# A change to a kernel

A Trainium2 kernel in raw Bass. Each change is traced through the code before it is run; then its result is given, and at the end why.

## The inputs

From the reference program:

~~~python
kernel_name = 'mk_metaformer_d1_conv_nchw256_r4_01f3b1'
~~~

The reference program's inputs, by name, type and shape:

~~~text
x: float32 [8, 64, 32, 32]
L0_conv_Wqkv: float32 [192, 64]
L0_conv_bqkv: float32 [192]
L0_conv_Wout: float32 [64, 64]
L0_conv_bout: float32 [64]
L0_ffn_Wr: float32 [64, 8]
L0_ffn_br: float32 [8]
L0_ffn_W1: float32 [8, 64, 128]
L0_ffn_b1: float32 [8, 128]
L0_ffn_W2: float32 [8, 128, 64]
L0_ffn_b2: float32 [8, 64]
L0_ffn_gamma: float32 [64]
L0_ffn_beta: float32 [64]
~~~

## The kernel

This version passes the check below. Parts that the changes do not touch are left out, as marked.

~~~python
from contextlib import ExitStack
import concourse.bass as bass
from concourse import mybir
from concourse.alu_op_type import AluOpType as ALU
F32 = mybir.dt.float32
F16 = mybir.dt.float16
BF16 = mybir.dt.bfloat16
U32 = mybir.dt.uint32
ACT = mybir.ActivationFunctionType
AX_X = mybir.AxisListType.X
P = 128
B, C, N = 8, 64, 1024
NP = B // 2
CH = N // P
G2 = 2 * CH
HALF = N // 2
HEADS = 8
D = C // HEADS
E, F = 8, 128
TOP = 2
RSQRT = 13.314428630185905
RS_A0, RS_A1, RS_A2, RS_A3 = -3.0727744284785232, 1.6324990948619877, 2.8033168883754556, 4.4108093219280375
CAPACITY = float(-(-(B * N * 5 // 4) // E))
EPS_C, EPS_T = 1e-6, 1e-5
S_U, S_W = 16.0, 64.0
# ... lines 26 to 38 left out
def build_program(nc, x_tok, x_cha, small, w12, consts, constb, out):
    with ExitStack() as ctx:
        def sb(name, shape, dt=F32):
            return ctx.enter_context(nc.sbuf_tensor(name, shape, dt))
        def sem(name):
            return ctx.enter_context(nc.semaphore(name))
# ... lines 45 to 47 left out
        w12_sb = sb("w12_sb", [P, E * F])
        XT = sb("XT", [P, NP, N])
        X = sb("X", [P, NP, N])
        T = sb("T", [P, NP, N])
        UT = sb("UT", [P, NP, CH, P + 2])
        U = sb("U", [P, NP, N])
        SQ = sb("SQ", [P, 2, N])
        UF = sb("UF", [P, NP, N])
        HI = sb("HI", [P, NP, N], F16)
        LO = sb("LO", [P, NP, N], F16)
# ... lines 58 to 64 stand in the diff
        w1hl = sb("w1hl", [P, E, 2, F], F16)
        w2c = sb("w2c", [P, E * C])
        b2c = sb("b2c", [P, E])
        bst = sb("bst", [P, NP, CH, 6])
        v1 = sb("v1", [P, NP * G2])
        rt1 = sb("rt1", [P, NP, G2])
        Gs = sb("Gs", [P, 2, 2 * (P + 2)])
        p1s = sb("p1s", [P, 2, 2, C])
# ... lines 73 to 82 left out
        RW = sb("RW", [P, 2, HALF])
        bst2 = sb("bst2", [P, NP, CH, 6])
        v2 = sb("v2", [P, NP * G2])
        nwt = sb("nwt", [P, 3, NP * G2])
# ... lines 87 to 114 stand in the diff
        c2 = sb("c2", [P, B])
        gtab = sb("gtab", [P, 1])
        mhalf = sb("mhalf", [P, 1])
        gc2 = sb("gc2", [P, 1])
        def w(name, p0=0, p1=P):
            a, b = OFF_W[name]
            return wsm[p0:p1, a:b]
        def cf(name, p0=0, p1=P):
            a, b = OFF_C[name]
            return cst[p0:p1, a:b]
# ... lines 125 to 127 left out
        def moments(i):
            src = small_bank[0][:, 0:HALF].rearrange("p (g r) -> p g r", r=32)
# ... lines 130 to 137 left out
        WQ, WK = slice(0, C), slice(C, 2 * C)
        pA = ctx.enter_context(nc.psum_tensor("pA", [P, N], F32))
        pB = ctx.enter_context(nc.psum_tensor("pB", [P, N], F32))
        pC = ctx.enter_context(nc.psum_tensor("pC", [P, N], F32))
        pS = ctx.enter_context(nc.psum_tensor("pS", [P, HALF], F32))
# ... lines 143 to 149 stand in the diff
        def pair_view(ap):
            return ap.rearrange("p (l c) -> p l c", l=2)
        ps_g = [q[:, 0:2 * G1] for q in small_bank]
        ps_p1 = [pair_view(q[:, 260:388]) for q in small_bank]
        ps_vb = [pair_view(q[:, 0:128]) for q in small_bank]
        ps_s = [pair_view(q[:, 128:256]) for q in small_bank]
        ps_aw = pB[:, 0:HALF]
        ps_b1, ps_mt, ps_cb = ps_p1, ps_vb, [q[:, 388:392] for q in small_bank]
# ... lines 158 to 172 stand in the diff
        s_xh = [[sem(f"s_xh{p}{h}") for h in range(2)] for p in range(2)]
        s_x = [sem(f"s_x{p}") for p in range(NP)]
        s_ut = [sem(f"s_ut{p}") for p in range(NP)]
# ... lines 176 to 184 stand in the diff
        def split3(engine, link, b, n, src, done):
            to = slice(b, b + n)
            link(engine.tensor_copy(R3[:, to, 0, :], src))
            engine.tensor_tensor(rd[:, to, :], src, R3[:, to, 0, :], ALU.subtract)
            link(engine.tensor_tensor(R3[:, to, 1, :], src, R3[:, to, 0, :], ALU.subtract))
            engine.tensor_tensor(R3[:, to, 2, :], rd[:, to, :], R3[:, to, 1, :], ALU.subtract).then_inc(done, 1)
        def add_residual(engine, queue, p, h):
# ... lines 192 to 194 left out
            engine.tensor_tensor(OUT[:, p, cols], V[:, p, cols], T[:, p, cols], ALU.add).then_inc(s_fin[2 * p + h], 1)
        def scale1(engine, queue, p):
            queue.wait_ge(s["pow1"], p // 2 + 1)
            for j0 in (0, CH // 2):
                j1 = j0 + CH // 2
                engine.tensor_tensor(
# ... lines 201 to 203 left out
                    .broadcast_to([P, CH // 2, 2, C]), ALU.mult).then_inc(s_ut[p], 1)
        @block.sync
        def _(sp):
            for p in range(2):
                sp.dma_start(XT[:, p, 0:HALF], x_tok[:, p, 0:HALF]).then_inc(s_xh[p][0], 16)
            sp.dma_start(wsm[:, :], small).then_inc(s_wsm, 16)
            for p in range(2, NP):
                sp.dma_start(XT[:, p, :], x_tok[:, p, :]).then_inc(s_xt[p], 16)
            for p in range(NP):
                for b in range(2):
                    for h in range(2):
                        sp.dma_start(X[h * C:(h + 1) * C, p, b * HALF:(b + 1) * HALF],
# ... lines 216 to 223 stand in the diff
            for p in range(1, NP):
                for half, src, done in ((0, HI, s["hi"]), (1, LO, s["lo"])):
# ... lines 226 to 232 stand in the diff
                        sp.dma_start(ST[half * C:(half + 1) * C, 2 * p:2 * p + 2, h * HALF:(h + 1) * HALF],
                                     src[h * C:(h + 1) * C, p, :].rearrange("c (b n) -> c b n", b=2)
                                     ).then_inc(s_st[p + 1], 16)
            for p in range(NP):
                for b in range(2):
                    if (p, b) == (NP - 1, 1):
                        for i in range(2):
                            sp.wait_ge(s_fin[2 * p + b], i + 1)
# ... lines 241 to 244 left out
                    sp.wait_ge(s_fin[2 * p + b], 1)
# ... lines 246 to 251 left out
        def _(act):
# ... lines 253 to 263 left out
            def evac_u(p):
                act.wait_ge(s["tb"], p + 1)
                nc.scalar.copy(U[:, p, :], ut[:, :]).then_inc(s["u"], 1)
            def softmax_exp(g):
                act.wait_ge(s["sms"], g + 1)
                for l in range(2):
                    last = nc.scalar.activation(Ex[:, g, l, :], sm[:, g, l, :], ACT.Exp, bias=nmx[:, g, l:l + 1],
                                                accum_out=ssum[:, g, 0, l:l + 1])
                last.then_inc(s["exs"], 1)
            def evac_b1(g):
                act.wait_ge(s["b1"], g + 1)
                nc.scalar.copy(B1s[:, g, :, :], ps_b1[g]).then_inc(s["b1s"], 1)
            def evac_mt(g):
                act.wait_ge(s["mt"], g + 1)
                nc.scalar.copy(MTs[:, 2 * g:2 * g + 2, :], ps_mt[g]).then_inc(s["mts"], 1)
            def split_w1(h):
# ... lines 280 to 287 stand in the diff
                    act.wait_ge(s["sc"], p - 1)
                nc.scalar.copy(SR[:, p % 2, :], ps_st[p][:, 0:2 * P]).then_inc(s["sr"], 1)
            def square_means():
                act.wait_ge(s["sc"], 2)
                nc.scalar.activation(msq[:, :].rearrange("p (g h) -> p g h", h=2), moments(0),
                                     ACT.Square).then_inc(s["msq"], 1)
            def square_t(p, b):
                act.wait_ge(s["t"], 2 * p + b + 1)
                cols = slice(b * HALF, (b + 1) * HALF)
                nc.scalar.activation(UF[:, p, cols], T[:, p, cols], ACT.Square).then_inc(s["sq2"], 1)
            def round_hi(p, b):
                act.wait_ge(s_uf[2 * p + b], 1)
# ... lines 300 to 336 left out
            nc.scalar.activation(UF[:, NP - 1, 0:HALF], cv[NP - 1][0], ACT.Identity,
                                 bias=cbs[:, B - 2:B - 1]).then_inc(s["cvb"], 1)
            evac_scores(1)
# ... lines 340 to 370 stand in the diff
                cols = slice(b * HALF, (b + 1) * HALF)
                nc.scalar.activation(SQ[:, 1, cols], y_ps[:, cols], ACT.Square,
                                     bias=c2[:, B - 2 + b:B - 1 + b]).then_inc(s["sq3"], 1)
            def evac_rows_last(b):
                act.wait_ge(s["row3"], NP + b)
                act.wait_ge(s["mom3"], NP - 2)
                nc.scalar.copy(RW[:, 1, b * P:(b + 1) * P], ps_last[b]).then_inc(s["rw3"], 1)
            def evac_z_last():
                act.wait_ge(s["gc"], 1)
                nc.scalar.activation(ZS[:, NP - 1, HALF:N], y_ps[:, HALF:N], ACT.Identity, bias=gc2[:, :],
                                     scale=w("gamma")).then_inc(s["zs"], 1)
# ... lines 382 to 386 left out
            def gelu(step, i):
                bias = gelu_bias(*unit(step, i))
# ... lines 389 to 391 left out
                nc.scalar.activation(H[:, step % 2, i, :], h_ps[i][:, :], ACT.Gelu, bias=bias,
                                     scale=1.0 / (S_U * S_W)).then_inc(s["gelu"], 1)
            def square_z(p):
                act.wait_ge(s["mm2"], TOP * (p + 1))
# ... lines 396 to 398 left out
                for n, b in enumerate((1, 0)):
                    if n:
                        act.wait_ge(s["zs"], 2 * p + 1)
                    cols = slice(b * HALF, (b + 1) * HALF)
                    nc.scalar.activation(SQ[:, p % 2, cols], y_ps[:, cols], ACT.Square,
                                         bias=c2[:, 2 * p + b:2 * p + b + 1]).then_inc(s["sq3"], 1)
            def evac_rows3(p):
                act.wait_ge(s["row3"], p + 1)
                if p >= 2:
# ... lines 408 to 414 stand in the diff
            gelu(1, 1)
            round_hi(1, 1)
            for b in range(2):
# ... lines 418 to 448 left out
        def _(pool):
            count = [0]
            def link(ins):
                count[0] += 1
                ins.then_inc(s["pool"], 1)
                pool.wait_ge(s["pool"], count[0])
            nc.gpsimd.memset(wz[:, :], 1.0).then_inc(s["wz"], 1)
            nc.gpsimd.memset(UT[:, :, :, 0:P + 2:P + 1], 1.0).then_inc(s["ones"], 1)
            nc.gpsimd.memset(bvbd[:, :], 0.0).then_inc(s["bvz"], 1)
            def low(p, b):
                if p == NP - 1:
                    pool.wait_ge(s["hi3"], b + 1)
                else:
                    pool.wait_ge(s["hi"], 2 * p + b + 1)
# ... lines 463 to 485 stand in the diff
                if p >= 2:
                    pool.wait_ge(s["mm2"], TOP * (p - 1))
                for k in range(TOP):
                    for b in range(2):
                        nc.gpsimd.tensor_tensor(w2g[:, p % 2, b, k, :], w2c[:, bass.ds(experts[k][b] * C, C)],
                                                wk[:, 2 * p + b, k:k + 1].broadcast_to([P, C]),
                                                ALU.mult).then_inc(s["g2"], 1)
            def root_last(b):
                pool.wait_ge(s["mh"], 1)
                pool.wait_ge(s["red3"], NP + b)
                cols = slice(b * G2 // 2, (b + 1) * G2 // 2)
                nc.gpsimd.tensor_tensor(r3[:, NP - 1, cols], v3[:, NP - 1, cols],
                                        mhalf[:, 0:1].broadcast_to([P, G2 // 2]), ALU.pow).then_inc(s["pow3"], 1)
# ... lines 499 to 505 stand in the diff
            pool.wait_ge(s["iota"], E)
            for h in range(2):
                nc.gpsimd.memset(wrbd[h * C:(h + 1) * C, 2 * E + h:2 * E + h + 1], C ** -0.5).then_inc(s["wrz"], 1)
                nc.gpsimd.memset(sqbd[h * C:(h + 1) * C, 2 * E + 2 + h:2 * E + 3 + h], 1.0).then_inc(s["wrz"], 1)
                pool.wait_ge(s["wrz"], 2 * h + 2)
            pool.wait_ge(s_ut[0], 2)
# ... lines 512 to 539 stand in the diff
            low(1, 0)
            gather_w2(1, experts)
            low(2, 0)
            low(2, 1)
# ... lines 544 to 562 left out
        def _(dve):
            count = [0]
            def link(ins, between=None):
                count[0] += 1
                ins.then_inc(s["dve"], 1)
                if between:
                    between()
                dve.wait_ge(s["dve"], count[0])
# ... lines 571 to 614 left out
                nc.vector.tensor_reduce(nmx[:, g, :], sm[:, g, :, :], AX_X, ALU.max, negate=True).then_inc(s["sms"], 1)
# ... lines 616 to 633 left out
            def turned_stats(p, b):
# ... lines 635 to 638 left out
                last.then_inc(s["bt"], 1)
            def squared_stats():
                dve.wait_ge(s["sc"], 2)
                dve.wait_ge(s["msq"], 1)
                nc.vector.tensor_tensor(square_sums(bst2, 0, 2), moments(1), msq[:, :].rearrange("p (g h) -> p g h", h=2),
                                        ALU.subtract).then_inc(s["bt"], 1)
            def rstd2():
                dve.wait_ge(s["bt"], NP + 1)
                dve.wait_ge(s["pow1"], NP // 2)
# ... lines 648 to 669 stand in the diff
                for j in range(CH):
                    last = token_stats(p, j)
            link(last)
# ... lines 673 to 693 left out
            turned_stats(2, 0)
            turned_stats(2, 1)
            turned_stats(3, 0)
# ... lines 697 to 767 stand in the diff
                                               over_e(i8_view[:, k, :]), ALU.is_equal)
            link(last)
            for k in range(TOP):
                last = nc.vector.tensor_tensor(be(hb[:, k, :]), be(hot_view[:, k, :]),
                                               w("b1T").unsqueeze(1).broadcast_to([P, B, E]), ALU.mult)
            link(last)
            for k in range(TOP):
                nc.vector.reduce_sum(b1s[:, k, :], be(hb[:, k, :]), AX_X).then_inc(s["b1d"], 1)
            dve.wait_ge(s["wkd"], 1)
            dve.wait_ge(s["b1d"], TOP)
# ... lines 778 to 792 left out
            def evac_z(p):
                dve.wait_ge(s["mm2"], TOP * (p + 1))
                for b in range(2):
# ... lines 796 to 800 left out
                    nc.vector.tensor_scalar(ZS[:, p, cols], y_ps[:, cols], c2[:, i:i + 1], w("gamma"),
                                            ALU.add, ALU.mult).then_inc(s["zs"], 1)
            def rstd3(p):
                dve.wait_ge(s["mom3"], p + 1)
                pm = moments_of(pM)
                nc.vector.tensor_scalar(by_half(v3[:, p, :]), pm[:, 0], RSQRT, RSQRT * EPS_T, ALU.mult,
                                        ALU.add).then_inc(s["red3"], 1)
                dve.wait_ge(s["red3"], p + 1)
                if p == 0:
                    dve.wait_ge(s["pow2"], 1)
                else:
                    dve.wait_ge(s["pow3"], p)
# ... lines 813 to 821 stand in the diff
                nc.vector.tensor_tensor(V[:, p, cols], ZS[:, p, cols], rb3[p][h], ALU.mult).then_inc(s["vv"], 1)
            def evac_z_first():
                dve.wait_ge(s["sq3"], 2 * NP - 1)
                nc.vector.tensor_scalar(ZS[:, NP - 1, 0:HALF], y_ps[:, 0:HALF], c2[:, B - 2:B - 1], w("gamma"),
                                        ALU.add, ALU.mult).then_inc(s["zs"], 1)
            def variance_last(b):
                dve.wait_ge(s["mom3"], NP + b)
                nc.vector.tensor_scalar(v3[:, NP - 1, b * G2 // 2:(b + 1) * G2 // 2].rearrange("p (q r) -> p q r", r=2),
                                        ps_last[b].rearrange("p (q r) -> p q r", r=32)[:, :, 0:2], 1.0, EPS_T,
                                        ALU.mult, ALU.add).then_inc(s["red3"], 1)
# ... lines 832 to 863 left out
        def _(pe):
            mm = nc.tensor.matmul
            def half(ap, b):
                return ap[b * C:(b + 1) * C]
            def gram(p):
# ... lines 869 to 883 left out
                    last = nc.tensor.transpose(ut[:, j * P:(j + 1) * P], UT[:, p, j, 1:P + 1], cf("ident"))
# ... lines 885 to 943 left out
                    last = nc.tensor.transpose(tt[:, j * P:(j + 1) * P], T[:, p, j * P:(j + 1) * P], cf("ident"))
# ... lines 945 to 967 left out
            def turn_scores(p):
# ... lines 969 to 975 left out
                    last = nc.tensor.transpose(ps_sc[p // 2][:, at:at + P], SR[:, p % 2, b * P:(b + 1) * P], cf("ident"))
                last.then_inc(s["sc"], 1)
# ... lines 978 to 982 left out
            def moment_columns(bank, n, rw, done):
                for k in range(n):
                    last = nc.tensor.transpose(bank[:, k * P:(k + 1) * P], rw[:, k * P:(k + 1) * P], cf("ident"))
                last.then_inc(done, 1)
            def turn(dst, l):
                return nc.tensor.transpose(dst, R3[:, l, :, :].rearrange("p k g -> p (k g)"), cb("identb"))
            def spread(dst, j0, n, p):
# ... lines 990 to 1021 stand in the diff
                        i = 2 * (b * CH // 2 + k) + h
# ... lines 1023 to 1036 stand in the diff
                    pe.wait_ge(s["vv"], min(2 * p + h, 2 * NP - 4))
                spread(rb3[p][h], h * CH // 2, CH // 2, p).then_inc(s["rb3"], 1)
            def centre_w1():
# ... lines 1040 to 1051 stand in the diff
                    for h in range(2):
                        last = mm(ps_w2[h][:, e * C:(e + 1) * C], half(w12_sb[:, HALF + e * F:HALF + (e + 1) * F], h),
                                  half(cf("cend"), h)[:, 0:C], start=True, stop=True)
                if part:
                    last.then_inc(s["w2p"], 1)
            def warm_up(n):
                pe.wait_ge(s["wz"], 1)
# ... lines 1059 to 1061 left out
            pe.wait_ge(s_cst, 16)
            pe.wait_ge(s_wsm, 16)
# ... lines 1064 to 1099 left out
            squares(1)
            turn_t(3, 0)
            turn_scores(0)
            turn_t(3, 1)
# ... lines 1104 to 1140 stand in the diff
                                  src[h * C:(h + 1) * C, p, b * HALF:(b + 1) * HALF],
                                  start=(n == 0), stop=(n == 2))
                last.then_inc(s["mm1"], 1)
            def residual3(p, batches=(0, 1)):
# ... lines 1145 to 1147 left out
                for b in batches:
                    if p == 0:
                        pe.wait_ge(s_uf[4 + b], 1)
# ... lines 1151 to 1188 left out
            def columns_last(b):
                pe.wait_ge(s["rw3"], NP + b)
                nc.tensor.transpose(ps_last[b], RW[:, 1, b * P:(b + 1) * P], cf("ident")).then_inc(s["mom3"], 1)
# ... lines 1192 to 1194 left out
            def spread_last(b):
                pe.wait_ge(s["pow3"], NP + b)
                for k in range(CH // 2):
                    for h in range(2):
                        i = b * G2 // 2 + 2 * k + h
                        dst = rb3[NP - 1][0][:, k * P:(k + 1) * P] if b == 0 else rb_last[k // 2][:, k % 2 * P:(k % 2 + 1) * P]
                        last = mm(half(dst, h), r3[:, NP - 1, i:i + 1].broadcast_to([P, C]), cf("ident"),
# ... lines 1202 to 1209 stand in the diff
            up(1, 1)
            residual3(0, (1,))
            down(0, 1)
# ... lines 1213 to 1257 left out
def kernel(x, L0_conv_Wqkv, L0_conv_bqkv, L0_conv_Wout, L0_conv_bout, L0_ffn_Wr, L0_ffn_br, L0_ffn_W1, L0_ffn_b1,
# ... lines 1259 to 1286 left out
    zero = np.zeros((C, C), np.float32)
# ... lines 1288 to 1313 left out
~~~

## The check

Each version is built for the chip and then run in the instruction-level simulator with its race detector on. The run must end, and the outputs must be finite and agree with the reference within bounds. A version can fail by a data race, a semaphore race, a deadlock, NaN or inf, wrong values, a read of memory that it has not written, or a refusal by the build. The simulator fills memory that was never written with NaN and refuses most reads of bytes that still belong to an earlier tile. The race detector takes semaphore waits and drains, with what follows from them, as order. Queue order serves between TensorE's matmuls and transposes, except in the row-tile case below; on another engine it does not order a compute instruction's write after an earlier compute instruction's read, whatever the distance. It also counts as data races, when nothing orders them, two engines on one PSUM bank and 32-partition quadrant, reads included; two matmuls from different row tiles of one tiling mode into one bank and quadrant; and two Pool instructions in which different Q7 cores both read or both write the same 16 partitions, the cores being counted from each operand's start partition. A wait on an engine's compute instruction covers its earlier compute instructions. Most reads of SBUF or PSUM bytes last written under another tensor's name are refused, padding included.

## Change 1, to the kernel above

~~~diff
--- before.py
+++ after.py
@@ -58,7 +58,7 @@
         ST = sb("ST", [P, B, N], F16)
         H = sb("H", [P, 2, 2, N])
         ZS, V, OUT = U, XT, XT
-        w1f = SQ[:, 0, :]
+        w1f = SQ[:, 0, 0:HALF]
         wTc = sb("wTc", [P, 3 * C])
         wvc = sb("wvc", [P, C])
         bqs = sb("bqs", [P, 1])
@@ -87,28 +87,40 @@
         r2 = sb("r2", [P, NP, G2])
         v3 = sb("v3", [P, NP, G2])
         r3 = sb("r3", [P, NP, G2])
-        rd = sb("rd", [P, 2, G2])
-        R3 = sb("R3", [P, 2, 3, G2], BF16)
-        RR = sb("RR", [3 * G2, 2, P], BF16)
+        rd = sb("rd", [P, 3, G2])
+        R3 = sb("R3", [P, 3, 3, G2], BF16)
+        RR = sb("RR", [3 * G2, 3, P], BF16)
         sw = sb("sw", [P, NP * P])
         wrbd = sb("wrbd", [P, 32])
         sqbd = sb("sqbd", [P, 32])
         msq = sb("msq", [P, 2 * G2])
         SR = sb("SR", [P, 2, 2 * P])
-        brz = sb("brz", [P, B * E])
-        ssw = sb("ssw", [P, B * E])
-        ones_m = sb("ones_m", [P, P])
-        rout = sb("rout", [P, 4, B * E])
-        rx = sb("rx", [P, 2, (E + 1) * B])
-        rsm = sb("rsm", [P, 8, B])
-        m8 = sb("m8", [P, B, 8])
-        i8 = sb("i8", [P, B, 8], U32)
-        wk = sb("wk", [P, B, TOP])
+        cendS = sb("cendS", [P, P])
+        ones = sb("ones", [B, P])
+        s8 = sb("s8", [P, B])
+        lm = sb("lm", [P, B, E])
+        ls = sb("ls", [P, E])
+        nlm = sb("nlm", [B, 1])
+        ex = sb("ex", [B, E])
+        es = sb("es", [B, 1])
+        ri = sb("ri", [B, 1])
+        fe = sb("fe", [B, 2, E])
+        rout = sb("rout", [B, E])
+        ex2 = sb("ex2", [B, E])
+        es2 = sb("es2", [B, 1])
+        ri2 = sb("ri2", [B, 1])
+        m8 = sb("m8", [B, 8])
+        i8 = sb("i8", [B, 8], U32)
+        e01 = sb("e01", [B, TOP])
+        de = sb("de", [B, 1])
+        eu = sb("eu", [B, 1])
+        dn = sb("dn", [B, 1])
+        val = sb("val", [B, 2 * TOP])
+        mk = sb("mk", [B, B, 2 * TOP])
+        wk = sb("wk", [P, B, 2 * TOP])
         w1g = sb("w1g", [P, 2, TOP, 2, 2, F], F16)
         w2g = sb("w2g", [P, 2, 2, TOP, C])
         iota = sb("iota", [P, E])
-        i8f = sb("i8f", [P, TOP, B])
-        hot = sb("hot", [P, TOP, B * E])
         hb = sb("hb", [P, 3, B * E])
         b1s = sb("b1s", [P, TOP, B])
         wz = sb("wz", [P, HALF], BF16)
@@ -143,7 +155,7 @@
         pM = ctx.enter_context(nc.psum_tensor("pM", [P, HALF], F32))
         ut, tt = pA, pA
         cv = [[pC[:, 0:HALF], pC[:, HALF:N]], [pS[:, :], pB[:, HALF:N]]] * 2
-        rb = [[pB[:, HALF:N], pA[:, HALF:N]], [pS[:, :], pM[:, :]], [pC[:, 0:HALF], pC[:, HALF:N]], [pS[:, :], pM[:, :]]]
+        rb = [[pB[:, HALF:N], pB[:, 0:HALF]], [pS[:, :], pM[:, :]], [pC[:, 0:HALF], pC[:, HALF:N]], [pS[:, :], pM[:, :]]]
         h_ps, y_ps = [pA, pB], pC
         G1 = P + 2
         small_bank = [pS, pB]
@@ -158,15 +170,15 @@
         ps_w1 = [pC[:, HALF:N], pA[:, 0:HALF]]
         ps_w2 = [pC[:, 0:HALF // 2], pC[:, HALF:HALF + HALF // 2]]
         ps_st, ps_sc = [pM, pM, pM, pC], [pS, pB]
-        ps_rt2 = pA[0:3 * G2, 0:P].bitcast(BF16)
+        ps_rt2 = pS[0:3 * G2, 0:3 * P // 2].bitcast(BF16)
         ps_rt3 = [pS[0:3 * G2, 0:P // 2].bitcast(BF16)] * (NP - 1)
         rb3 = [[pS[:, :], pS[:, :]]] * (NP - 2) + [[pS[:, :], pB[:, HALF:N]], [pA[:, 0:HALF]]]
         rb_last = [pA[:, HALF:HALF + HALF // 2], pM[:, 0:HALF // 2]]
         ps_last = [pM[:, 0:P], pB[:, 0:P]]
         ps_i8, ps_hot, ps_hb = (pS[:, 0:TOP * B], pS[:, HALF // 4:HALF // 4 + TOP * B * E],
                                 pS[:, HALF // 2:HALF // 2 + 2 * B * E])
-        ps_lg = pM[:, 0:B * E]
-        px = [pB[:, i * B * E:(i + 1) * B * E] for i in range(3)]
+        ps_lq, ps_bc = pM[:, 2 * P:2 * P + B * E], pM[:, 3 * P:3 * P + 2 * TOP * B]
+        ps_lg, ps_load = [pM[0:B, 3 * P - (i + 1) * E:3 * P - i * E] for i in range(2)]
         s_cst, s_cstb, s_wsm, s_w1, s_w2 = sem("s_cst"), sem("s_cstb"), sem("s_wsm"), sem("s_w1"), sem("s_w2")
         s_uf = [sem(f"s_uf{i}") for i in range(B)]
         s_xt = [sem(f"s_xt{p}") for p in range(NP)]
@@ -176,9 +188,9 @@
         s_fin = [sem(f"s_fin{i}") for i in range(2 * NP)]
         s_st = [sem(f"s_st{p}") for p in range(NP + 1)]
         s_out = [sem(f"s_out{p}") for p in range(NP)]
-        names = ("ones wz iota onesm brz wrz wrd w1f wcp wcv bvz bvd gram gs tb u p1 p1s s_ps sms exs a_sb b1 b1s mt mts "
+        names = ("ones wz iota ones8 s8 cs zero wrz wrd w1f wcp wcv bvz bvd gram gs tb u p1 p1s s_ps sms exs a_sb b1 b1s mt mts "
                  "cbs conv t mh gc cvb t3 sq2 sqz msq st sr w1p w1h w1l w2p w2v pow1 tt bt sc red2 pow2 rb hi hi3 lo lo11 lg rexp1 rexp2 "
-                 "s2 rt2 rr2 ssw half_tanh rx1 rx2 rx3 wkd top w1g_first w1g "
+                 "s2 rt2 rr2 scs lq ls nlm ri load rout m8 rexp3 de mk bc lo01 w1l0 wkd top w1g "
                  "g2 b1d c2d mm1 gelu mm2 zs sq3 row3 rw3 mom3 red3 pow3 s3 rt3 rr3 rb3 vv tbeta dve pool").split()
         s = {n: sem("s_" + n) for n in names}
         block = ctx.enter_context(nc.Block())
@@ -216,8 +228,8 @@
                                      x_cha[b * C:(b + 1) * C, p, h * HALF:(h + 1) * HALF]).then_inc(s_x[p], 16)
             for b in range(2):
                 cols = slice(b * HALF, (b + 1) * HALF)
-                for half, src, done in ((0, HI, s["hi"]), (1, LO, s["lo"])):
-                    sp.wait_ge(done, b + 1)
+                for half, src, done in ((0, HI, s["hi"]), (1, LO, s["lo"] if b == 0 else s["lo01"])):
+                    sp.wait_ge(done, 1 if half else b + 1)
                     for h in range(2):
                         sp.dma_start(ST[half * C:(half + 1) * C, b, h * HALF:(h + 1) * HALF],
                                      src[h * C:(h + 1) * C, 0, cols]).then_inc(s_st[b], 16)
@@ -226,7 +238,7 @@
                     if (p, half) == (NP - 1, 0):
                         sp.wait_ge(s["hi3"], 2)
                     else:
-                        sp.wait_ge(done, 2 * p + 2 - half)
+                        sp.wait_ge(done, 2 * p if half else 2 * p + 2)
                     if half:
                         sp.wait_ge(s["lo11"], 1)
                     for h in range(2):
@@ -280,8 +292,13 @@
                 act.wait_ge(s["w1p"], h + 1)
                 src = ps_w1[h].rearrange("p (e f) -> p e f", f=F)
                 e = slice(h * E // 2, (h + 1) * E // 2)
-                nc.scalar.mul(w1hl[:, e, 0, :], src, S_W).then_inc(s["w1h"], 1)
-                nc.scalar.mul(w1f[:, h * HALF:(h + 1) * HALF], ps_w1[h], S_W).then_inc(s["w1f"], 1)
+                nc.scalar.copy(w1hl[:, e, 0, :], src).then_inc(s["w1h"], 1)
+                if h:
+                    nc.scalar.copy(w1f, ps_w1[h]).then_inc(s["w1f"], 1)
+            def copy_scores(g):
+                act.wait_ge(s["sc"], 2 * g + 2)
+                nc.scalar.copy(sw[:, 2 * g * P:2 * (g + 1) * P].rearrange("p (j r) -> p j r", r=2 * E),
+                               ps_sc[g][:, 0:4 * P].rearrange("p (j r) -> p j r", r=32)[:, :, 0:2 * E]).then_inc(s["scs"], 1)
             def evac_scores(p):
                 act.wait_ge(s["st"], p + 1)
                 if p >= 2:
@@ -340,31 +357,29 @@
             square_means()
             evac_scores(2)
             evac_scores(3)
+            nc.scalar.mul(ps_lq, cf("ident")[:, 0:B * E], 0.0).then_inc(s["zero"], 1)
+            copy_scores(0)
             split_w1(0)
+            copy_scores(1)
             split_w1(1)
+            act.wait_ge(s["nlm"], 1)
+            nc.scalar.activation(ex[:, :], ps_lg, ACT.Exp, bias=nlm[:, :], accum_out=es[:, :]).then_inc(s["rexp1"], 1)
             round_hi(0, 0)
-            act.wait_ge(s["rx1"], 1)
-            nc.scalar.activation(px[0], rout[:, 1, :], ACT.Exp).then_inc(s["rexp1"], 1)
             act.wait_ge(s["rt2"], 1)
-            nc.scalar.copy(RR[:, :, :], ps_rt2.rearrange("p (k n) -> p k n", k=2)).then_inc(s["rr2"], 1)
+            nc.scalar.copy(RR[:, :, :], ps_rt2.rearrange("p (k n) -> p k n", k=3)).then_inc(s["rr2"], 1)
             round_hi(0, 1)
-            act.wait_ge(s["w2p"], 1)
-            for h in range(2):
-                nc.scalar.copy(w2c[:, h * HALF // 2:(h + 1) * HALF // 2], ps_w2[h]).then_inc(s["w2v"], 1)
+            act.wait_ge(s["rout"], 1)
+            nc.scalar.activation(ex2[:, :], rout[:, :], ACT.Exp, accum_out=es2[:, :]).then_inc(s["rexp2"], 1)
+            act.wait_ge(s["m8"], 1)
+            nc.scalar.activation(e01[:, :], m8[:, 0:TOP], ACT.Exp).then_inc(s["rexp2"], 1)
+            act.wait_ge(s["top"], 1)
+            first = {(0, 0): nc.scalar.value_load(i8[0:1, 0:1], min_val=0, max_val=E - 1)}
+            act.wait_ge(s["de"], 1)
+            nc.scalar.activation(eu[:, :], de[:, :], ACT.Exp, scale=ri2[:, :]).then_inc(s["rexp3"], 1)
             nc.scalar.activation(gtab[:, :], w("bout"), ACT.Gelu)
-            act.wait_ge(s["top"], 1)
-            first = {(0, 0): nc.scalar.value_load(i8[0:1, 0, 0:1], min_val=0, max_val=E - 1)}
-            act.wait_ge(s["w1h"], 2)
-            act.wait_ge(s["w1l"], 2)
-            nc.scalar.copy(w1g[:, 0, 0, 0, :, :], w1hl[:, bass.ds(first[0, 0], 1), :, :]).then_inc(s["w1g_first"], 1)
-            act.wait_ge(s["rx2"], 1)
-            nc.scalar.activation(rx[:, 1, :], rx[:, 0, :], ACT.Tanh, scale=0.5).then_inc(s["rexp2"], 1)
-            def half_tanh():
-                act.wait_ge(s["rx3"], 1)
-                nc.scalar.activation(rsm[:, 7, :], rsm[:, 6, :], ACT.Tanh, scale=0.5).then_inc(s["half_tanh"], 1)
             def first_expert(k, b):
                 if (k, b) not in first:
-                    first[k, b] = nc.scalar.value_load(i8[0:1, b, k:k + 1], min_val=0, max_val=E - 1)
+                    first[k, b] = nc.scalar.value_load(i8[b:b + 1, k:k + 1], min_val=0, max_val=E - 1)
                 return first[k, b]
             def square_last(b):
                 act.wait_ge(s["mm2"], TOP * NP - 1 + b)
@@ -408,7 +423,6 @@
                     act.wait_ge(s["mom3"], p - 1)
                 nc.scalar.copy(RW[:, p % 2, 0:HALF // 2], pM[:, 0:HALF // 2]).then_inc(s["rw3"], 1)
             gelu(0, 0)
-            half_tanh()
             gelu(0, 1)
             gelu(1, 0)
             round_hi(1, 0)
@@ -463,23 +477,24 @@
                 cols = slice(b * HALF, (b + 1) * HALF)
                 nc.gpsimd.tensor_tensor(LO[:, p, cols], UF[:, p, cols], HI[:, p, cols],
                                         ALU.subtract).then_inc(s["lo"], 1)
-            def low_w1(h):
-                pool.wait_ge(s["w1f"], h + 1)
-                e = slice(h * E // 2, (h + 1) * E // 2)
-                nc.gpsimd.tensor_tensor(w1hl[:, e, 1, :],
-                                        w1f[:, h * HALF:(h + 1) * HALF].rearrange("p (e f) -> p e f", f=F),
-                                        w1hl[:, e, 0, :], ALU.subtract).then_inc(s["w1l"], 1)
+            def low_w1():
+                pool.wait_ge(s["w1f"], 1)
+                nc.gpsimd.tensor_tensor(w1hl[:, E // 2:E, 1, :], w1f.rearrange("p (e f) -> p e f", f=F),
+                                        w1hl[:, E // 2:E, 0, :], ALU.subtract).then_inc(s["w1l"], 1)
             def load_expert(p, k, b):
-                return nc.gpsimd.value_load(i8[0:1, 2 * p + b, k:k + 1], min_val=0, max_val=E - 1)
+                return nc.gpsimd.value_load(i8[2 * p + b:2 * p + b + 1, k:k + 1], min_val=0, max_val=E - 1)
             def gather_w1(p, k, b, expert):
                 if p >= 2:
                     pool.wait_ge(s["mm1"], 2 * TOP * (p - 1))
                 nc.gpsimd.tensor_copy(w1g[:, p % 2, k, b, :, :], w1hl[:, bass.ds(expert, 1), :, :]).then_inc(s["w1g"], 1)
             def load_experts(p):
-                pool.wait_ge(s["top"], min(p + 1, 3))
-                experts = [[load_expert(p, k, b) for b in range(2)] for k in range(TOP)]
+                experts = [[0, 0] for k in range(TOP)]
+                if p:
+                    experts = [[load_expert(p, k, b) for b in range(2)] for k in range(TOP)]
                 for k in range(TOP):
                     for b in range(2):
+                        if p == 0:
+                            experts[k][b] = load_expert(p, k, b)
                         gather_w1(p, k, b, experts[k][b])
                 return experts
             def gather_w2(p, experts):
@@ -499,7 +514,7 @@
             nc.gpsimd.memset(wrbd[:, :], 0.0).then_inc(s["sqz"], 1)
             nc.gpsimd.memset(sqbd[:, :], 0.0).then_inc(s["sqz"], 1)
             nc.gpsimd.memset(mhalf[:, :], -0.5).then_inc(s["mh"], 1)
-            nc.gpsimd.memset(ones_m[:, :], 1.0 / (S_U * N)).then_inc(s["onesm"], 1)
+            nc.gpsimd.memset(ones[:, :], 1.0).then_inc(s["ones8"], 1)
             for e in range(E):
                 nc.gpsimd.memset(iota[:, e:e + 1], float(e)).then_inc(s["iota"], 1)
             pool.wait_ge(s["sqz"], 2)
@@ -512,28 +527,24 @@
             pool.wait_ge(s_xh[1][0], 16)
             pool.wait_ge(s_xh[1][1], 16)
             scale1(nc.gpsimd, pool, 1)
-            pool.wait_ge(s_wsm, 16)
-            nc.gpsimd.tensor_copy(brz[:, :].rearrange("p (b e) -> p b e", e=E),
-                                  w("br").unsqueeze(1).broadcast_to([P, B, E])).then_inc(s["brz"], 1)
+            pool.wait_ge(s_cst, 16)
+            nc.gpsimd.tensor_scalar(cendS[:, :], cf("cend"), S_W, None, ALU.mult).then_inc(s["cs"], 1)
+            link(nc.gpsimd.tensor_tensor(s8[:, :], cf("ident")[:, 0:B], cf("ident")[:, 32:32 + B], ALU.add))
+            link(nc.gpsimd.tensor_tensor(s8[:, :], s8[:, :], cf("ident")[:, 64:64 + B], ALU.add))
+            nc.gpsimd.tensor_tensor(s8[:, :], s8[:, :], cf("ident")[:, 96:96 + B], ALU.add).then_inc(s["s8"], 1)
             pool.wait_ge(s["cvb"], 1)
             pool.wait_ge(s_x[NP - 1], 64)
             nc.gpsimd.tensor_tensor(T[:, NP - 1, 0:HALF], UF[:, NP - 1, 0:HALF], X[:, NP - 1, 0:HALF],
                                     ALU.add).then_inc(s["t3"], 1)
             pool.wait_ge(s["pow2"], 1)
-            split3(nc.gpsimd, link, 0, 2, r2[:, 1:NP:2, :], s["s2"])
-            low_w1(0)
-            low_w1(1)
+            split3(nc.gpsimd, link, 0, NP - 1, r2[:, 1:NP, :], s["s2"])
+            low_w1()
             low(0, 0)
-            low(0, 1)
             pool.wait_ge(s["top"], 1)
-            pool.wait_ge(s["w1h"], 2)
-            pool.wait_ge(s["w1l"], 2)
+            pool.wait_ge(s["w1l"], 1)
+            pool.wait_ge(s["w1l0"], 1)
+            experts = load_experts(0)
             pool.wait_ge(s["w2v"], 2)
-            experts = [[0, 0], [0, 0]]
-            for k, b in ((0, 1), (1, 0), (1, 1)):
-                experts[k][b] = load_expert(0, k, b)
-                gather_w1(0, k, b, experts[k][b])
-            experts[0][0] = load_expert(0, 0, 0)
             pool.wait_ge(s["wkd"], 1)
             gather_w2(0, experts)
             experts = load_experts(1)
@@ -648,22 +659,9 @@
                 link(nc.vector.tensor_scalar(v2[:, :].rearrange("p (k h) -> p k h", h=2), square_sums(bst2, 0, NP),
                                              RSQRT / (C * S_U ** 2), RSQRT * EPS_T / S_U ** 2, ALU.mult, ALU.add))
                 rsqrt(v2[:, :], NP * G2, r2[:, :, :].rearrange("p n k -> p (n k)"), s["pow2"])
-            def weigh_scores(g):
-                dve.wait_ge(s["sc"], 2 * g + 2)
-                dve.wait_ge(s["pow2"], 1)
-                src = ps_sc[g][:, 0:4 * P].rearrange("p (j r) -> p j r", r=32)[:, :, 0:2 * E]
-                link(nc.vector.tensor_tensor(
-                    sw[:, 2 * g * P:2 * (g + 1) * P].rearrange("p (j h e) -> p j h e", h=2, e=E),
-                    src.rearrange("p j (h e) -> p j h e", h=2),
-                    r2[:, 2 * g:2 * g + 2, :].rearrange("p n (j h) -> p (n j) h", h=2).unsqueeze(3)
-                    .broadcast_to([P, 2 * CH, 2, E]), ALU.mult))
-            def sum_scores(g):
-                return nc.vector.reduce_sum(ssw[:, 4 * g * E:4 * (g + 1) * E].rearrange("p (b e) -> p b e", e=E),
-                                            sw[:, 2 * g * P:2 * (g + 1) * P].rearrange("p (b k e) -> p b e k", b=4, e=E),
-                                            AX_X)
             def normal2(p, b):
                 i = 2 * p + b
-                dve.wait_ge(s["rb"], i + 1)
+                dve.wait_ge(s["rb"], 2 * (0, 2, 1, 3)[p] + b + 1)
                 cols = slice(b * HALF, (b + 1) * HALF)
                 nc.vector.tensor_tensor(UF[:, p, cols], T[:, p, cols], rb[p][b], ALU.mult).then_inc(s_uf[i], 1)
             for p in range(2):
@@ -697,71 +695,66 @@
             turned_stats(3, 1)
             squared_stats()
             rstd2()
-            weigh_scores(0)
-            weigh_scores(1)
-            for g in range(2):
-                last = sum_scores(g)
-            last.then_inc(s["ssw"], 1)
+            dve.wait_ge(s["w1h"], 1)
+            nc.vector.tensor_tensor(w1hl[:, 0:E // 2, 1, :], ps_w1[0].rearrange("p (e f) -> p e f", f=F),
+                                    w1hl[:, 0:E // 2, 0, :], ALU.subtract).then_inc(s["w1l0"], 1)
+            dve.wait_ge(s["lq"], 1)
+            dve.wait_ge(s["s8"], 1)
+            link(nc.vector.scalar_tensor_tensor(out=lm[:, :, :], in0=ps_lq.rearrange("p (b e) -> p b e", e=E),
+                                                scalar=1.0 / (S_U * N),
+                                                in1=s8[:, :].unsqueeze(2).broadcast_to([P, B, E]),
+                                                op0=ALU.mult, op1=ALU.mult))
+            nc.vector.reduce_sum(ls[:, :], lm[:, :, :].rearrange("p b e -> p e b"), AX_X).then_inc(s["ls"], 1)
             normal2(0, 0)
+            dve.wait_ge(s["lg"], 1)
+            nc.vector.tensor_reduce(nlm[:, :], ps_lg, AX_X, ALU.max, negate=True).then_inc(s["nlm"], 1)
+            dve.wait_ge(s["rexp1"], 1)
+            nc.vector.reciprocal(ri[:, :], es[:, :]).then_inc(s["ri"], 1)
+            normal2(0, 1)
+            dve.wait_ge(s["load"], 1)
+            dve.wait_ge(s["ri"], 1)
+            link(nc.vector.reciprocal(fe[:, 0, :], ps_load))
+            link(nc.vector.tensor_scalar(fe[:, 1, :], fe[:, 0, :], CAPACITY / N, 1.0, ALU.mult, ALU.min))
+            nc.vector.scalar_tensor_tensor(out=rout[:, :], in0=ex[:, :], scalar=ri[:, :], in1=fe[:, 1, :],
+                                           op0=ALU.mult, op1=ALU.mult).then_inc(s["rout"], 1)
+            dve.wait_ge(s["rout"], 1)
+            nc.vector.max(m8[:, :], rout[:, :]).then_inc(s["m8"], 1)
+            dve.wait_ge(s["m8"], 1)
+            nc.vector.max_index(i8[:, :], m8[:, :], rout[:, :]).then_inc(s["top"], 1)
+            dve.wait_ge(s["rexp2"], 2)
+            nc.vector.reciprocal(ri2[:, :], es2[:, :])
+            nc.vector.tensor_tensor(de[:, :], e01[:, 1:2], e01[:, 0:1], ALU.subtract).then_inc(s["de"], 1)
+            dve.wait_ge(s["w2p"], 1)
+            for h in range(2):
+                nc.vector.tensor_copy(w2c[:, h * HALF // 2:(h + 1) * HALF // 2], ps_w2[h]).then_inc(s["w2v"], 1)
+            dve.wait_ge(s["top"], 1)
+            nc.vector.tensor_copy(val[:, TOP:2 * TOP], i8[:, 0:TOP])
+            dve.wait_ge(s["rexp3"], 1)
+            link(nc.vector.tensor_scalar(dn[:, :], eu[:, :], 1.0, None, ALU.add))
+            link(nc.vector.reciprocal(val[:, 0:1], dn[:, :]))
+            link(nc.vector.tensor_tensor(val[:, 1:2], val[:, 0:1], eu[:, :], ALU.mult))
+            nc.vector.tensor_tensor(mk[:, :, :], val[:, :].unsqueeze(1).broadcast_to([B, B, 2 * TOP]),
+                                    s8[0:B, :].unsqueeze(2).broadcast_to([B, B, 2 * TOP]), ALU.mult).then_inc(s["mk"], 1)
+            dve.wait_ge(s["hi"], 2)
+            nc.vector.tensor_tensor(LO[:, 0, HALF:N], UF[:, 0, HALF:N], HI[:, 0, HALF:N],
+                                    ALU.subtract).then_inc(s["lo01"], 1)
+            dve.wait_ge(s["bc"], 1)
+            nc.vector.tensor_copy(wk[:, :, :], ps_bc.rearrange("p (b k) -> p b k", b=B)).then_inc(s["wkd"], 1)
+            normal2(1, 0)
+            normal2(2, 0)
+            normal2(1, 1)
+            normal2(2, 1)
             def be(ap):
                 return ap.rearrange("p (b e) -> p b e", e=E)
             def over_e(ap):
                 return ap.unsqueeze(2).broadcast_to([P, B, E])
-            dve.wait_ge(s["lg"], 1)
-            link(nc.vector.tensor_reduce(rsm[:, 0, :], be(ps_lg), AX_X, ALU.max))
-            nc.vector.tensor_tensor(be(rout[:, 1, :]), be(ps_lg), over_e(rsm[:, 0, :]),
-                                    ALU.subtract).then_inc(s["rx1"], 1)
-            normal2(0, 1)
-            dve.wait_ge(s["rexp1"], 1)
-            link(nc.vector.reduce_sum(rsm[:, 1, :], be(px[0]), AX_X))
-            link(nc.vector.reciprocal(rsm[:, 2, :], rsm[:, 1, :]))
-            link(nc.vector.tensor_tensor(be(px[1]), be(px[0]), over_e(rsm[:, 2, :]), ALU.mult))
-            link(nc.vector.reduce_sum(rsm[:, 3, :], px[1].rearrange("p (b e) -> p e b", e=E), AX_X))
-            link(nc.vector.reciprocal(px[2][:, 0:B], rsm[:, 3, :]))
-            link(nc.vector.tensor_scalar(rsm[:, 5, :], px[2][:, 0:B], CAPACITY / N, 1.0, ALU.mult, ALU.min))
-            link(nc.vector.tensor_tensor(be(rout[:, 3, :]), be(px[1]),
-                                         rsm[:, 5, :].unsqueeze(1).broadcast_to([P, B, E]), ALU.mult))
-            def largest(i):
-                return nc.vector.max(m8[:, i, :], rout[:, 3, i * E:(i + 1) * E])
-            def indices(i):
-                return nc.vector.max_index(i8[:, i, :], m8[:, i, :], rout[:, 3, i * E:(i + 1) * E])
-            largest(0)
-            link(largest(1), lambda: (largest(2), largest(3)))
-            indices(0)
-            indices(1).then_inc(s["top"], 1)
-            for i in range(4, B):
-                last = largest(i)
-            link(last)
-            nc.vector.tensor_tensor(rx[:, 0, B * E:], m8[:, :, 1], m8[:, :, 0], ALU.subtract)
-            nc.vector.tensor_tensor(be(rx[:, 0, 0:B * E]), be(rout[:, 3, :]),
-                                    m8[:, :, 0:1].broadcast_to([P, B, E]), ALU.subtract).then_inc(s["rx2"], 1)
-            normal2(2, 0)
-            dve.wait_ge(s["rexp2"], 1)
-            link(nc.vector.tensor_scalar(rx[:, 0, :], rx[:, 1, :], -1.0, 1.0, ALU.mult, ALU.add))
-            link(nc.vector.reciprocal(rx[:, 1, :], rx[:, 0, :]))
-            link(nc.vector.reduce_sum(rsm[:, 0, :], be(rx[:, 1, 0:B * E]), AX_X))
-            link(nc.vector.tensor_scalar(rsm[:, 1, :], rsm[:, 0, :], E / 2.0, None, ALU.subtract))
-            link(nc.vector.reciprocal(rsm[:, 2, :], rsm[:, 1, :]))
-            nc.vector.scalar_tensor_tensor(out=rsm[:, 6, :], in0=rx[:, 1, B * E:], scalar=1.0, in1=rsm[:, 2, :],
-                                           op0=ALU.subtract, op1=ALU.mult).then_inc(s["rx3"], 1)
-            normal2(2, 1)
-            dve.wait_ge(s["half_tanh"], 1)
-            nc.vector.tensor_scalar(wk[:, :, 0], rsm[:, 7, :], -0.5, 0.5, ALU.mult, ALU.add)
-            nc.vector.tensor_scalar(wk[:, :, 1], rsm[:, 7, :], 0.5, 0.5, ALU.mult, ALU.add).then_inc(s["wkd"], 1)
-            indices(2)
-            indices(3).then_inc(s["top"], 1)
-            for b in range(2):
-                normal2(1, b)
-            for i in range(4, B):
-                last = indices(i)
-            last.then_inc(s["top"], 1)
-            dve.wait_ge(s["top"], 3)
             dve.wait_ge(s["iota"], E)
+            dve.wait_ge(s["wkd"], 1)
             i8_view = ps_i8.rearrange("p (k b) -> p k b", k=TOP)
             hot_view = ps_hot.rearrange("p (k n) -> p k n", k=TOP)
             hb_view = ps_hb.rearrange("p (k n) -> p k n", k=2)
             for k in range(TOP):
-                last = nc.vector.tensor_copy(i8_view[:, k, :], i8[:, :, k])
+                last = nc.vector.tensor_copy(i8_view[:, k, :], wk[:, :, TOP + k])
             link(last)
             for k in range(TOP):
                 last = nc.vector.tensor_tensor(be(hot_view[:, k, :]), iota[:, :].unsqueeze(1).broadcast_to([P, B, E]),
@@ -813,9 +806,7 @@
                 rsqrt(v3[:, p, :], G2, r3[:, p, :], s["pow3"])
             def rows3(p):
                 dve.wait_ge(s["rt3"], p + 1)
-                if p >= 2:
-                    dve.wait_ge(s["rb3"], 2 * (p - 1))
-                nc.vector.tensor_copy(RR[:, p % 2, :], ps_rt3[p]).then_inc(s["rr3"], 1)
+                nc.vector.tensor_copy(RR[:, p, :], ps_rt3[p]).then_inc(s["rr3"], 1)
             def scale_z(p, h):
                 dve.wait_ge(s["rb3"], 2 * p + h + 1)
                 cols = slice(h * HALF, (h + 1) * HALF)
@@ -990,32 +981,32 @@
                 for k in range(n):
                     j = j0 + k
                     last = mm(dst[:, k * P:(k + 1) * P], cb("sel")[0:3 * G2, j * P:(j + 1) * P],
-                              RR[:, p % 2, :], start=True, stop=True)
+                              RR[:, p, :], start=True, stop=True)
                 return last
             def turn2():
                 pe.wait_ge(s_cstb, 16)
                 pe.wait_ge(s["s2"], 1)
-                pe.wait_ge(s["w1f"], 2)
-                for i in range(2):
+                pe.wait_ge(s["scs"], 2)
+                for i in range(NP - 1):
                     last = turn(ps_rt2[:, i * P:(i + 1) * P], i)
                 last.then_inc(s["rt2"], 1)
             def spread2(p, b):
                 pe.wait_ge(s["pow2"], 1)
-                if p % 2:
-                    pe.wait_ge(s["rr2"], 1)
                 if p == 0:
                     pe.wait_ge(s["t"], 2 * NP - 1)
                     pe.wait_ge(s["bt"], NP + 1)
-                elif p == 1:
-                    pe.wait_ge(s["lg"], 1)
-                    pe.wait_ge(s["rx1"], 1)
+                    pe.wait_ge(s["scs"], 2)
+                else:
+                    pe.wait_ge(s["rr2"], 1)
+                if p == 1:
+                    pe.wait_ge(s["bc" if b == 0 else "wkd"], 1)
                 elif p == 2:
                     pe.wait_ge(s["w2v"], 2)
-                else:
+                elif p == 3:
                     pe.wait_ge(s["c2d"], 1)
                     pe.wait_ge(s_uf[2 + b], 1)
-                if p % 2:
-                    spread(rb[p][b], b * CH // 2, CH // 2, p // 2).then_inc(s["rb"], 1)
+                if p:
+                    spread(rb[p][b], b * CH // 2, CH // 2, p - 1).then_inc(s["rb"], 1)
                     return
                 for k in range(CH // 2):
                     for h in range(2):
@@ -1023,14 +1014,29 @@
                         last = mm(half(rb[p][b][:, k * P:(k + 1) * P], h), r2[:, p, i:i + 1].broadcast_to([P, C]),
                                   cf("ident"), start=True, stop=True)
                 last.then_inc(s["rb"], 1)
-            def bias_logits():
-                pe.wait_ge(s["brz"], 1)
-                pe.wait_ge(s["sr"], NP)
-                mm(ps_lg, cf("ident"), brz[:, :], start=True, stop=False)
+            def sum_scores():
+                pe.wait_ge(s["zero"], 1)
+                pe.wait_ge(s["scs"], 2)
+                pe.wait_ge(s["pow2"], 1)
+                rt = r2[:, :, :].rearrange("p n (b j) -> p (n b) j", b=2)
+                for h in range(2):
+                    for q in range(4):
+                        last = mm(ps_lq[32 * q:32 * q + B, :].rearrange("p (b e) -> p b e", e=E), rt[:, :, 2 * q + h],
+                                  sw[:, :].rearrange("p (b q c) -> p b q c", b=B, q=4)[:, :, q, h * E:(h + 1) * E],
+                                  start=(h == 0), stop=(h == 1))
+                last.then_inc(s["lq"], 1)
             def logits():
-                pe.wait_ge(s["ssw"], 1)
-                pe.wait_ge(s["onesm"], 1)
-                mm(ps_lg, ones_m[:, :], ssw[:, :], start=False, stop=True).then_inc(s["lg"], 1)
+                pe.wait_ge(s["s8"], 1)
+                mm(ps_lg, cf("ident")[0:B, 0:B], w("br", 0, B), start=True, stop=False)
+                pe.wait_ge(s["ls"], 1)
+                mm(ps_lg, s8[:, :], ls[:, :], start=False, stop=True).then_inc(s["lg"], 1)
+            def loads():
+                pe.wait_ge(s["ri"], 1)
+                mm(ps_load, ri[:, :].broadcast_to([B, B]), ex[:, :], start=True, stop=True).then_inc(s["load"], 1)
+            def choice():
+                pe.wait_ge(s["ones8"], 1)
+                pe.wait_ge(s["mk"], 1)
+                mm(ps_bc, ones[:, :], mk[:, :, :].rearrange("p b k -> p (b k)"), start=True, stop=True).then_inc(s["bc"], 1)
             def spread3(p, h):
                 pe.wait_ge(s["rr3"], p + 1)
                 if 2 * p + h >= 1:
@@ -1040,12 +1046,13 @@
                 pe.wait_ge(s_w1, 32)
                 pe.wait_ge(s["t"], 2 * NP - 2)
                 pe.wait_ge(s["bt"], 3)
+                pe.wait_ge(s["cs"], 1)
                 for h in range(2):
-                    mm(ps_w1[h], half(cf("cend"), h), half(w12_sb[:, 0:HALF], h), start=True,
+                    mm(ps_w1[h], half(cendS[:, :], h), half(w12_sb[:, 0:HALF], h), start=True,
                        stop=True).then_inc(s["w1p"], 1)
             def centre_w2(part):
                 pe.wait_ge(s_w2, 32)
-                pe.wait_ge(s["w1f"], 2)
+                pe.wait_ge(s["w1l0"], 1)
                 pe.wait_ge(s["t"], 2 * NP - 2)
                 pe.wait_ge(s["sr"], NP)
                 for e in range(part * E // 4, (part + 1) * E // 4):
@@ -1104,37 +1111,34 @@
             turn_scores(1)
             scores(2)
             scores(3)
+            centre_w1()
             turn_scores(2)
             turn_scores(3)
-            centre_w1()
-            bias_logits()
+            sum_scores()
             spread2(0, 0)
+            logits()
             spread2(0, 1)
-            logits()
             turn2()
+            loads()
             for i in range(2):
                 centre_w2(i)
             for b in range(2):
-                spread2(1, b)
-            for b in range(2):
                 spread2(2, b)
-            pe.wait_ge(s["w1h"], 2)
-            pe.wait_ge(s["w1l"], 2)
+            pe.wait_ge(s["w1f"], 1)
             def up(step, i):
                 p, k, b = unit(step, i)
-                if (step, b) == (0, 0):
-                    pe.wait_ge(s["w1g_first"], 1)
-                else:
-                    pe.wait_ge(s["w1g"], 2 * (TOP * p + k) + b)
+                pe.wait_ge(s["w1g"], 2 * (TOP * p + k) + b + 1)
                 if step >= 1:
                     pe.wait_ge(s["gelu"], 2 * (step - 1) + i + 1)
                 for n, (a, src, done) in enumerate(((0, HI, s["hi"]), (1, HI, s["hi"]), (0, LO, s["lo"]))):
                     if (k, p, b, n) == (0, 1, 1, 2):
                         pe.wait_ge(s["lo11"], 1)
+                    elif (k, p, b, n) == (0, 0, 1, 2):
+                        pe.wait_ge(s["lo01"], 1)
                     elif (p, n) == (NP - 1, 0):
                         pe.wait_ge(s["hi3"], b + 1)
                     elif k == 0 and n != 1:
-                        pe.wait_ge(done, 2 * p + b + 1 - (n == 2 and p >= 2))
+                        pe.wait_ge(done, 2 * p + b + 1 - ((p >= 1) + (p >= 2) if n == 2 else 0))
                     for h in range(2):
                         last = mm(h_ps[i][:, h * HALF:(h + 1) * HALF],
                                   w1g[h * C:(h + 1) * C, p % 2, k, b, a, :],
@@ -1202,8 +1206,11 @@
                                   start=True, stop=True)
                     if k == 3 or (b and k == 1):
                         last.then_inc(s["rb3"], 1)
-            for b in range(2):
-                up(0, b)
+            up(0, 0)
+            choice()
+            up(0, 1)
+            for b in range(2):
+                spread2(1, b)
             up(1, 0)
             residual3(0, (0,))
             down(0, 0)
~~~

### Trace

1. The hunks in order.
- `w1f` becomes half of SQ row 0. `rd`, `R3` and `RR` grow to three planes. The 128-partition router tiles give way to 8-partition ones (`ex`, `rout`, `m8`, `i8`, `val`, `mk`), plus `cendS`, `ones`, `s8`, `lm`, `ls`.
- `rb[0][1]` moves to pB[0:512] and `ps_rt2` to pS. `ps_lq` is pM[256:320], `ps_load` pM[0:8, 368:376], `ps_lg` pM[0:8, 376:384], `ps_bc` pM[384:416].
- Semaphores change, among them `zero scs lq ls nlm ri load mk bc lo01 w1l0`. SP's LO counts change.
- ACT: `split_w1`, `copy_scores`, a zeroing of `ps_lq`, new exps, and `first_expert` rows.
- Pool: `low_w1`, `cendS`, `s8`, `split3` over three planes, and all gathers.
- DVE: the router on 8 partitions, `w1l0`, `lo01`, a new normal2 order, and `rows3` without its `rb3` wait.
- PE: `turn2`, `spread2`, `sum_scores`, `logits`, `loads`, `choice`, an earlier `centre_w1`, and new waits in `up`.

2. Weights. `cendS` carries the factor 64, so `ps_w1` is already scaled and both copies drop S_W. DVE waits `w1h` 1 and writes low parts for experts 0..3. Pool waits `w1f` 1 and writes experts 4..7. Pool's gathers follow `w1l` 1 and `w1l0` 1. Could `square_z(0)` overwrite `w1f` in SQ row 0 too soon? It waits `mm2` 2, which follows `up`, `w1g` and Pool's `low_w1`. Closed.

3. Earlier `centre_w1`. `ps_w1[0]` is pC[512:1024], last holding cv[2][1], and `t` >= 6 covers that read. `ps_w1[1]` is pA[0:512], read by turned_stats(3, 0), the third `bt`, which is awaited. `scores(3)` uses pC's other bank. These placements hold.

4. `sw` and `sum_scores` shapes. `copy_scores(g)` fills 16 chunks of 16 columns, 256 per g and 512 in all. `sw` as (b q c) is 8 x 4 x 16. `rt` merges steps 16 and 8 into one of 8, and index 2q+h matches r2's b*8+2k+h. For q = 0, 1, 2, 3 the outputs start at partitions 0, 32, 64, 96, each 8 partitions by 64 columns. h=0 starts each quadrant and h=1 accumulates. The diagonal in (batch, batch') is kept by `s8`, which is one where p % 32 == b. The other 24 partitions of each quadrant would hold old bytes, but ACT writes zeros over all 128 first and PE waits `zero`. The values are finite and right.

5. Who touches bank pM next? pM is [128, 512] fp32, which is 2 KiB per partition and thus a single bank. PE's order is `sum_scores()`, `spread2(0, 0)`, `logits()`. DVE's first reader is the `scalar_tensor_tensor` with `in0=ps_lq...`, after `dve.wait_ge(s["lq"], 1)` and `s8`. It reads partitions 0..127, quadrant 0 included. `ls` is incremented by the later `reduce_sum`.

6. Is that read finished before PE writes pM again? `logits` says:
`pe.wait_ge(s["s8"], 1)`
`mm(ps_lg, cf("ident")[0:B, 0:B], w("br", 0, B), start=True, stop=False)`
`pe.wait_ge(s["ls"], 1)`
The first matmul writes pM partitions 0..7, columns 376..383: same bank, quadrant 0. The `ls` wait stands after it. `s8` is incremented by Pool well before DVE's read and says nothing about it.

7. Could `spread2(0, 0)` supply the edge? Its waits are `pow2` 1, `t` 7, `bt` 5 and `scs` 2. DVE's `pow2`, `t` and `bt` come from work up to `rstd2`, before the `ps_lq` read, and `scs` is ACT's. It issues eight matmuls into pB[512:1024] and increments `rb`, which PE does not await. From `lq` = 1 on, DVE's read and PE's spread plus bias matmul run freely. Disjoint columns do not help: the Trainium skill's PSUM page says two engines on one bank and quadrant collide whatever the address, with no arbitration by the hardware. The pair is unordered on every schedule.

8. The other pM accesses. ACT's exp reads `ps_lg` after `nlm`. `loads` waits `ri`, which follows `rexp1`, so both readers of `ps_lg` are done. `choice` waits `mk`, after DVE's `ps_load` read. spread2(1, 0) goes to pS and spread2(1, 1) to pM, the latter after `wkd`, which follows the `ps_bc` read. Only the bias matmul stands outside this pattern.

9. pB and pS. rb[0][1] in pB[0:512] overwrites `ps_sc[1]` after `scs` 2. up(0, 1) into pB waits `hi` 2, which follows both normal2(0, b). `ps_rt2` takes pS columns 0..191 after `scs` 2, with DVE's moment reads finished before `pow2`, hence before `s2`.

10. Counts. Pool's `lo` goes (0,0)=1, (1,0)=2, (2,0)=3. `up` asks 2 for p=1, b=0 and 5-2=3 for p=2, b=0, while (0,1) uses `lo01` and (1,1) uses `lo11`. SP asks 2p: 2 for p=1 with `lo11`, 4 for p=2. These agree. normal2's `rb` counts map p=2 to 3..4 and p=1 to 5..6, matching PE's order 0, 2, 1.

11. Router. `ri2` is written just before `de`'s increment, and ACT waits `de`, which covers it. `val`'s index copy is covered by the later linked waits before `mk`. Each awaited increment lies earlier in the chain, so no cycle appears.

12. Weighing. Values, counts and progress hold in the printed lines. The certain fault is the PSUM conflict on bank pM, quadrant 0, between DVE's `ps_lq` read and PE's bias matmul into `ps_lg`. The forecast is a data race.

Verdict before the run: it fails with a data race (chance of passing: 6 in 100).

### Result

The version failed with a data race.

~~~text
PsumBankConflict: PSUM bank conflict (core 0): Activation READ(pS) and the earlier DVE READ(pS) both use PSUM bank 6, partitions 0-31, and nothing orders them: the earlier instruction is DVE instruction #96 and engine Activation is only synchronized with DVE instructions through #87.
Prior Instruction I-1050 : DVE TensorTensor wait:S[s_msq]>=1 out=[dt.float32@bst2_set+2:[[192, 128], [3, 32]]] in=[dt.float32@pS_set+18:[[512, 128], [32, 16], [1, 2]], dt.float32@msq_set:[[32, 128], [1, 32]]] op=AluOpType.subtract  update:S[s_bt]++1
Current Instruction I-206 : ACT TensorCopy wait:S[s_sc]>=2 out=[dt.float32@sw_set:[[512, 128], [1, 256]]] in=[dt.float32@pS_set:[[512, 128], [32, 16], [1, 16]]]  update:S[s_scs]++1
~~~

## Trying a fix

The message is about bank pS: `copy_scores(0)` on ACT waits only `sc` 2, while DVE's `squared_stats` reads the moments there after `msq` 1, then raises `bt` to 5. ACT knows DVE through #87; that read is #96. The change moved the score reads from DVE to ACT and lost the order. ACT must wait `bt` NP + 1 in `copy_scores`, which leaves `square_means` free to feed that read. The same slip stands twice more. Step 6's bias matmul enters pM before `ls`, so that wait moves up. DVE's `ps_i8` write into pS follows `normal2(1, 0)`'s read of `rb[1][0]` without a covering wait, since `top` 3 was dropped; `s_uf[2]` supplies it.

~~~diff
--- before.py
+++ after.py
@@ -298,4 +298,5 @@
             def copy_scores(g):
                 act.wait_ge(s["sc"], 2 * g + 2)
+                act.wait_ge(s["bt"], NP + 1)
                 nc.scalar.copy(sw[:, 2 * g * P:2 * (g + 1) * P].rearrange("p (j r) -> p j r", r=2 * E),
                                ps_sc[g][:, 0:4 * P].rearrange("p (j r) -> p j r", r=32)[:, :, 0:2 * E]).then_inc(s["scs"], 1)
@@ -750,4 +751,5 @@
                 return ap.unsqueeze(2).broadcast_to([P, B, E])
             dve.wait_ge(s["iota"], E)
+            dve.wait_ge(s_uf[2], 1)
             dve.wait_ge(s["wkd"], 1)
             i8_view = ps_i8.rearrange("p (k b) -> p k b", k=TOP)
@@ -1028,6 +1030,6 @@
             def logits():
                 pe.wait_ge(s["s8"], 1)
+                pe.wait_ge(s["ls"], 1)
                 mm(ps_lg, cf("ident")[0:B, 0:B], w("br", 0, B), start=True, stop=False)
-                pe.wait_ge(s["ls"], 1)
                 mm(ps_lg, s8[:, :], ls[:, :], start=False, stop=True).then_inc(s["lg"], 1)
             def loads():
~~~

Each wait names an increment at or after the read it must cover. `bt` 5 needs only `msq` and turns issued ahead of `copy_scores`; `ls` needs `lq`, issued before `logits`; `s_uf[2]` is raised earlier in DVE's own queue. No cycle appears. The main risk is a further fault hidden by this first one, such as a left-out user of `wk`, whose last dimension doubled, or another unordered bank access. A pass is more likely than not. Chance of passing: 68 in 100.

The patched version passed the check.

The run confirms that the three waits together pass; the patched version was not run on a chip. It cures the reported pS fault. `copy_scores` and ACT's later work now start after `squared_stats`, and PE's bias matmul gives up its overlap with DVE's `ls` work. The `ls` and `s_uf[2]` hunks follow from the printed waits, but no run tested either alone, so neither is proven necessary for the check.

## Why change 1 failed

The deciding rule is stated by the check and by the Trainium skill's PSUM page: two engines may not use one bank and quadrant at once, reads included. In the kernel before change 1, `weigh_scores(0)` read `ps_sc[0]` on DVE, which also ran `squared_stats`, so no second engine was involved. The page measured ScalarE and VectorE reads colliding, with an error and wrong data; a chip would be harmed whenever these two overlap, which was not run.

The trace in hindsight. The outcome was reached by another cause: the trace rests on pM, PE against DVE, and the message names pS.

Step 12's "The certain fault" is false as a single one: the pS pair is another and was reported first. Step 4 took up `copy_scores` for shapes alone, and step 9 set pS only against PE's `turn2`, so ACT's new read was never set against `squared_stats`.

The pM doubt of steps 5 to 7 has no run of its own. By the printed waits it is likely real, and the patched version closes it by waiting `ls` before the bias matmul.

Step 9 also left out DVE's own write of `ps_i8` into pS after its read in `normal2(1, 0)`. The printed waits leave that pair open, and the patched version orders it; no run tested it alone either. Step 2 rested partly on left-out lines, those in which `mm2` is incremented.

To carry over. When a PSUM read moves to another engine, list every other engine's read of that bank and quadrant as well as the writes, and find what orders each against the moved read, in either direction. A shared producer count such as `sc` 2 releases both readers and orders neither against the other.
